# A change to a kernel

A Trainium2 kernel in Tile for eight cores. Each change is traced through the code before it is run; then its result is given, and at the end why.

## The reference

~~~python
import numpy as np
import jax
import jax.numpy as jnp
def _softmax(x, axis=-1):
    return jax.nn.softmax(x, axis=axis)
def _gelu(x):
    return jax.nn.gelu(x, approximate=True)
def _silu(x):
    return jax.nn.silu(x)
def _sigmoid(x):
    return jax.nn.sigmoid(x)
def _layernorm(x, axis=-1, eps=1e-05):
    m = jnp.mean(x, axis=axis, keepdims=True)
    v = jnp.var(x, axis=axis, keepdims=True)
    return (x - m) / jnp.sqrt(v + eps)
def _scatter_add(tgt, idx, src, axis=0):
    return tgt.at[idx].add(src)
def _segment_sum(src, seg, n):
    return jax.ops.segment_sum(src, seg, n)
kernel_name = 'mk_sandwich_d1_jaxref_r4_e679bc'
def setup_float32(seed: int=0):
    np.random.seed(seed)
    _w = jnp.asarray
    def _L0_attn_setup():
        import jax, jax.numpy as jnp
        import numpy as np
        HIDDEN = 512
        N_HEADS = 16
        HEAD_DIM = HIDDEN // N_HEADS
        BATCH = 2
        SEQ = 512
        key = jax.random.key(0)
        ks = jax.random.split(key, 9)
        std = HIDDEN ** (-0.5)
        inp = {'hidden_states': jax.random.normal(ks[0], (BATCH, SEQ, HIDDEN), dtype=jnp.float32), 'q_w': jax.random.normal(ks[1], (HIDDEN, HIDDEN), dtype=jnp.float32) * std, 'k_w': jax.random.normal(ks[2], (HIDDEN, HIDDEN), dtype=jnp.float32) * std, 'v_w': jax.random.normal(ks[3], (HIDDEN, HIDDEN), dtype=jnp.float32) * std, 'o_w': jax.random.normal(ks[4], (HIDDEN, HIDDEN), dtype=jnp.float32) * std, 'q_b': jnp.zeros((HIDDEN,), dtype=jnp.float32), 'k_b': jnp.zeros((HIDDEN,), dtype=jnp.float32), 'v_b': jnp.zeros((HIDDEN,), dtype=jnp.float32), 'o_b': jnp.zeros((HIDDEN,), dtype=jnp.float32)}
        return inp
    _L0_attn_in = _L0_attn_setup()
    def _L0_ffn_setup():
        import jax, jax.numpy as jnp
        import numpy as np
        HIDDEN = 512
        INTER = 2048
        BATCH, LOCAL_SEQ = (2, 1024)
        key = jax.random.key(0)
        k1, k2, k3 = jax.random.split(key, 3)
        h_shard = jax.random.normal(k1, (BATCH, LOCAL_SEQ, HIDDEN), dtype=jnp.float32)
        w_gate_up = jax.random.normal(k2, (2 * INTER, HIDDEN), dtype=jnp.float32) * 0.02
        w_down = jax.random.normal(k3, (HIDDEN, INTER), dtype=jnp.float32) * 0.02
        return {'h_shard': h_shard, 'w_gate_up': w_gate_up, 'w_down': w_down}
    _L0_ffn_in = _L0_ffn_setup()
    _d = {'L0_attn_hidden_states': _L0_attn_in['hidden_states'], 'L0_attn_q_w': _L0_attn_in['q_w'], 'L0_attn_k_w': _L0_attn_in['k_w'], 'L0_attn_v_w': _L0_attn_in['v_w'], 'L0_attn_o_w': _L0_attn_in['o_w'], 'L0_attn_q_b': _L0_attn_in['q_b'], 'L0_attn_k_b': _L0_attn_in['k_b'], 'L0_attn_v_b': _L0_attn_in['v_b'], 'L0_attn_o_b': _L0_attn_in['o_b'], 'L0_ffn_w_gate_up': _L0_ffn_in['w_gate_up'], 'L0_ffn_w_down': _L0_ffn_in['w_down']}
    _x0 = _d['L0_attn_hidden_states']
    _d['L0_attn_hidden_states'] = jax.random.normal(jax.random.fold_in(jax.random.key(0), 1), (2, 1024, 512), dtype=_x0.dtype)
    del _x0
    return _d
def reference_float32(L0_attn_hidden_states, L0_attn_q_w, L0_attn_k_w, L0_attn_v_w, L0_attn_o_w, L0_attn_q_b, L0_attn_k_b, L0_attn_v_b, L0_attn_o_b, L0_ffn_w_gate_up, L0_ffn_w_down):
    def _L0_attn_ref(hidden_states, q_w, k_w, v_w, o_w, q_b, k_b, v_b, o_b):
        import jax, jax.numpy as jnp
        import numpy as np
        HIDDEN = 512
        N_HEADS = 16
        HEAD_DIM = HIDDEN // N_HEADS
        BATCH = 2
        SEQ = 512
        b, s, _ = hidden_states.shape
        def proj(w, bias):
            y = hidden_states @ w.T + bias
            return y.reshape(b, s, N_HEADS, HEAD_DIM).transpose(0, 2, 1, 3)
        q = proj(q_w, q_b)
        k = proj(k_w, k_b)
        v = proj(v_w, v_b)
        scale = 1.0 / jnp.sqrt(jnp.float32(HEAD_DIM))
        scores = jnp.einsum('bhqd,bhkd->bhqk', q, k) * scale
        qi = jnp.arange(s)[:, None]
        ki = jnp.arange(s)[None, :]
        scores = jnp.where(ki > qi, -jnp.inf, scores)
        attn = jax.nn.softmax(scores.astype(jnp.float32), axis=-1).astype(q.dtype)
        out = jnp.einsum('bhqk,bhkd->bhqd', attn, v)
        out = out.transpose(0, 2, 1, 3).reshape(b, s, HIDDEN)
        return out @ o_w.T + o_b
    def _L0_ffn_ref(h_shard, w_gate_up, w_down):
        import jax, jax.numpy as jnp
        import numpy as np
        HIDDEN = 512
        INTER = 2048
        BATCH, LOCAL_SEQ = (2, 1024)
        batch, local_seq, hidden = h_shard.shape
        gate_up = jnp.einsum('bsh,oh->bso', h_shard, w_gate_up)
        gate, up = jnp.split(gate_up, 2, axis=-1)
        h = jax.nn.silu(gate) * up
        out = jnp.einsum('bsi,hi->bsh', h, w_down)
        return out
    x = L0_attn_hidden_states
    x = x + _layernorm(_L0_attn_ref(_layernorm(x, axis=-1), L0_attn_q_w, L0_attn_k_w, L0_attn_v_w, L0_attn_o_w, L0_attn_q_b, L0_attn_k_b, L0_attn_v_b, L0_attn_o_b), axis=-1)
    x = x + _layernorm(_L0_ffn_ref(_layernorm(x, axis=-1), L0_ffn_w_gate_up, L0_ffn_w_down), axis=-1)
    return x
_drawn_inputs = setup_float32
def setup_float32(seed=0):
    import zlib
    import numpy as np
    out = dict(_drawn_inputs(seed))
    spreads = {'L0_attn_q_b': (0.0, 0.1),
     'L0_attn_k_b': (0.0, 0.1),
     'L0_attn_v_b': (0.0, 0.1),
     'L0_attn_o_b': (0.0, 0.1)}
    factors = {}
    for name, (base, spread) in spreads.items():
        noise = np.random.default_rng([zlib.crc32(name.encode()), seed]).standard_normal(out[name].shape)
        drawn = base * np.exp(spread * noise) if base else spread * noise
        out[name] = jnp.asarray(drawn.astype(out[name].dtype))
    for name, factor in factors.items():
        out[name] = (out[name] * factor).astype(out[name].dtype)
    return out
def setup_inputs():
    return {k: jnp.asarray(v).astype(jnp.bfloat16) for k, v in setup_float32(0).items()}
def reference(**inputs):
    out = reference_float32(**{k: v.astype(jnp.float32) for k, v in inputs.items()})
    return jax.tree.map(lambda v: v.astype(jnp.bfloat16), out)
~~~

## The kernel

This version passes the check below.

~~~python
from concourse import mybir, bass
from concourse.libnrt import PhysicalAddress, get_dma_mask_from_physical, logical_to_physical_core_id
ET = mybir.EngineType
ALU = mybir.AluOpType
AF = mybir.ActivationFunctionType
BF = mybir.dt.bfloat16
F32 = mybir.dt.float32
EPS = 1e-5
SCALE = 1.0 / (32.0 ** 0.5)
GROUPS = [list(range(8))]
def input_shard_spec():
    r8 = ("core_a", "core_b", "hbm")
    j4 = ("core_b", "hbm")
    return {
        "L0_attn_hidden_states": ("core_a", None, None),
        "L0_attn_q_w": (j4, None),
        "L0_attn_k_w": (j4, None),
        "L0_attn_v_w": (j4, None),
        "L0_attn_q_b": (j4,),
        "L0_attn_k_b": (j4,),
        "L0_attn_v_b": (j4,),
        "L0_attn_o_w": (r8, None),
        "L0_ffn_w_gate_up": (r8, None),
        "L0_ffn_w_down": (None, r8),
    }
def peer_of(arm, rank):
    base = arm.logical - arm.logical % 8
    ph = logical_to_physical_core_id(base + rank, node_id_4=arm.node_id_4, trn_type="TRN2")
    return ph, PhysicalAddress.from_phys(ph)
def kernel(tc, ins, outs):
    nc = tc.nc
    x_in = ins["L0_attn_hidden_states"]
    out = outs[0]
    with (
        tc.sbuf_pool(name="const", bufs=1) as cp,
        tc.sbuf_pool(name="work", bufs=2) as wp,
        tc.sbuf_pool(name="pp", bufs=12) as ppool,
        tc.psum_pool(name="big", bufs=2) as big,
        tc.psum_pool(name="acc", bufs=1) as accp,
        tc.manual_schedule(),
    ):
        xt = cp.tile([128, 8, 512], BF, name="xt")
        xown = cp.tile([128, 2, 512], BF, name="xown")
        xs = cp.tile([128, 2, 512], BF, name="xs")
        wq_raw = cp.tile([128, 3, 512], BF, name="wq_raw")
        o_raw = cp.tile([64, 512], BF, name="o_raw")
        gu_raw = cp.tile([128, 4, 512], BF, name="gu_raw")
        d_raw = cp.tile([128, 4, 256], BF, name="d_raw")
        qb = cp.tile([128, 1], BF, name="qb")
        kb = cp.tile([128, 1], BF, name="kb")
        qb32 = cp.tile([128, 1], F32, name="qb32")
        kb32 = cp.tile([128, 1], F32, name="kb32")
        vb = cp.tile([128, 128], BF, name="vb")
        ob = cp.tile([1, 512], BF, name="ob")
        ident = cp.tile([128, 128], BF, name="ident")
        trim = cp.tile([128, 128], BF, name="trim")
        ones = cp.tile([128, 128], BF, name="ones")
        onesj = cp.tile([128, 4, 32], BF, name="onesj")
        sel = cp.tile([128, 4, 4, 32], BF, name="sel")
        eps = cp.tile([128, 1], F32, name="eps")
        mhalf = cp.tile([128, 4], F32, name="mhalf")
        wqkvT = cp.tile([128, 3, 4, 128], BF, name="wqkvT")
        wa_snd = cp.tile([128, 256 + 1024], BF, name="wa_snd")
        wa = cp.tile([128, 8, 256 + 1024], BF, name="wa")
        wb_snd = cp.tile([128, 1024], BF, name="wb_snd")
        wbf = cp.tile([128, 8, 1024], BF, name="wbf")
        d_snd = cp.tile([128, 1024], BF, name="d_snd")
        wdf = cp.tile([128, 8, 1024], BF, name="wdf")
        o_snd = wa_snd[:, :256].rearrange("p (h c) -> p h c", h=4)
        wo = wa[:, :, :256].rearrange("p r (h c) -> p r h c", h=4)
        wgu = [w.rearrange("p r (q h c) -> p q r h c", q=2, h=4) for w in (wa[:, :, 256:], wbf[:])]
        wd = wdf[:].rearrange("p r (b h) -> p r b h", b=2)
        xnT = [cp.tile([128, 4, 4, 128], BF, name=f"xnT{t}") for t in range(2)]
        qT = [cp.tile([128, 512], BF, name=f"qT{t}") for t in range(2)]
        kT = [cp.tile([128, 512], BF, name=f"kT{t}") for t in range(2)]
        vv = [cp.tile([128, 4, 128], BF, name=f"vv{t}") for t in range(2)]
        at_snd = [cp.tile([128, 4, 128], BF, name=f"at_snd{t}") for t in range(2)]
        at_rcv = [cp.tile([128, 4, 128], BF, name=f"at_rcv{t}") for t in range(2)]
        fin = [[cp.tile([128, 256], BF, name=f"fin{t}{c}") for c in range(2)] for t in range(2)]
        fall = [[[cp.tile([128, 4, 256], BF, name=f"fall{t}{c}{b}") for b in range(2)] for c in range(2)] for t in range(2)]
        xv = x_in[0].rearrange("(n p) f -> p n f", p=128)
        guv = ins["L0_ffn_w_gate_up"].rearrange("(a p) h -> p a h", p=128)
        for n in range(4):
            nc.sync.dma_start(out=xt[:, n], in_=xv[:, n])
        for n in (0, 1):
            nc.sync.dma_start(out=wq_raw[:, n, :], in_=ins[f"L0_attn_{'qkv'[n]}_w"][:, :])
        nc.sync.dma_start(out=gu_raw[:, 0:2], in_=guv[:, 0:2])
        nc.sync.dma_start(out=o_raw[:], in_=ins["L0_attn_o_w"][:, :])
        for n in (4, 6):
            nc.sync.dma_start(out=xt[:, n : n + 2], in_=xv[:, n : n + 2])
        nc.sync.dma_start(out=wq_raw[:, 2, :], in_=ins["L0_attn_v_w"][:, :])
        nc.sync.dma_start(out=qb[:], in_=ins["L0_attn_q_b"].rearrange("(p o) -> p o", o=1))
        nc.sync.dma_start(out=kb[:], in_=ins["L0_attn_k_b"].rearrange("(p o) -> p o", o=1))
        nc.sync.dma_start(out=vb[:], in_=ins["L0_attn_v_b"].rearrange("(o f) -> o f", o=1).to_broadcast([128, 128]))
        nc.sync.dma_start(out=gu_raw[:, 2:4], in_=guv[:, 2:4])
        nc.sync.dma_start(out=d_raw[:], in_=ins["L0_ffn_w_down"].rearrange("(a p) i -> p a i", p=128))
        nc.sync.dma_start(out=ob[:], in_=ins["L0_attn_o_b"].rearrange("(o f) -> o f", o=1))
        pid = nc.sync.partition_id()
        xo = x_in[0].rearrange("(t k p) f -> k p t f", t=2, k=4, p=128)
        nc.sync.dma_start(out=xown[:], in_=xo[bass.ds(pid % 4, 1)].rearrange("k p t f -> p (k t) f"))
        nc.vector.memset(ones[:], 1.0)
        nc.vector.memset(mhalf[:], -0.5)
        nc.vector.memset(eps[:], EPS)
        nc.scalar.preload_act_table_set("exp_and_others")
        nc.gpsimd.memset(ident[:], 0.0)
        nc.gpsimd.affine_select(out=ident[:], in_=ident[:], compare_op=ALU.not_equal, fill=1.0, base=0, pattern=[[-1, 128]], channel_multiplier=1)
        nc.gpsimd.memset(trim[:], 1.0)
        nc.gpsimd.affine_select(out=trim[:], in_=trim[:], compare_op=ALU.is_ge, fill=0.0, base=0, pattern=[[1, 128]], channel_multiplier=-1)
        nc.gpsimd.memset(sel[:], 0.0)
        nc.gpsimd.affine_select(out=sel[:], in_=sel[:], compare_op=ALU.not_equal, fill=1.0, base=0, pattern=[[-1, 4], [-32, 4], [0, 32]], channel_multiplier=1)
        nc.gpsimd.memset(onesj[:], 0.0)
        for j in range(4):
            nc.gpsimd.memset(onesj[:].rearrange("p j (a b) -> p j a b", b=4)[:, j, :, j], 1.0)
        def warm_up(tile, n):
            for _ in range(n):
                nc.tensor.matmul(tile, ones[:], ones[:].unsqueeze(1).to_broadcast([128, 4, 128]), start=True, stop=True)
        def stats(src, tag):
            st = wp.tile([128, 6], F32, name=f"st_{tag}")
            mv = wp.tile([128, 2], F32, name=f"mv_{tag}")
            rs = wp.tile([128, 1], F32, name=f"rs_{tag}")
            ve = wp.tile([128, 1], F32, name=f"ve_{tag}")
            nc.vector.bn_stats(st[:], src)
            nc.vector.bn_aggr(mv[:], st[:])
            nc.vector.tensor_scalar(ve[:], mv[:, 1:2], EPS, None, ALU.add)
            nc.gpsimd.tensor_tensor(rs[:], ve[:], mhalf[:, 0:1], ALU.pow)
            return mv, rs
        def transposes(srcs, width, tag="big"):
            pt = (big if tag == "big" else accp).tile([128, 8, 128], BF, name="pt", tag=tag)
            for i, s in enumerate(srcs):
                nc.tensor.transpose(pt[:, i, :width], s, ident[: s.shape[0], : s.shape[0]])
            return pt[:, : len(srcs), :width]
        def exchange_attention(cc, t, sem):
            for arm in tc.SwitchCoreId([ET.Pool], n=128):
                r = arm.logical % 8
                tr = []
                for k in range(4):
                    _, pa = peer_of(arm, r // 4 * 4 + k)
                    tr.append(bass.RemoteDMATransfer(
                        dma_engine_mask=0xF << (4 * k), srcs=[at_snd[t][:, k]],
                        dsts=[bass.Dst(at_rcv[t][:, r % 4], rid=pa.rid, pnc=pa.pnc, write_sem=sem.sem)]))
                cc.remote_dma_fused(tr)
            cc.wait_inc(sem, 16, acquire=[at_rcv[t][:]])
        def to_rank0(cc, t, sems):
            for arm in tc.SwitchCoreId([ET.Pool], n=128):
                r = arm.logical % 8
                ph, pa = peer_of(arm, 0)
                mask = get_dma_mask_from_physical(int(arm) % 128, ph)
                for c in range(2):
                    sem = sems[(2 * (r // 4) + c) % len(sems)].sem
                    cc.remote_dma_fused([bass.RemoteDMATransfer(
                        dma_engine_mask=mask, srcs=[fin[t][c][:]],
                        dsts=[bass.Dst(fall[t][c][r // 4][:, r % 4], rid=pa.rid, pnc=pa.pnc, write_sem=sem)])])
                if r == 0:
                    n = [sum(get_dma_mask_from_physical(peer_of(arm, 4 * b + k)[0], ph).bit_count() for k in range(4)) for b in range(2)]
                    if len(sems) == 1:
                        cc.wait_inc(sems[0], 2 * sum(n), acquire=[f[:] for fc in fall[t] for f in fc])
                    else:
                        for c in range(2):
                            for b in range(2):
                                cc.wait_inc(sems[2 * b + c], n[b], acquire=[fall[t][c][b][:]])
        st0 = cp.tile([128, 8, 6], F32, name="st0")
        mv0 = cp.tile([128, 8, 2], F32, name="mv0")
        ve0 = cp.tile([128, 8], F32, name="ve0")
        rs0 = cp.tile([128, 8], F32, name="rs0")
        junk = cp.tile([128, 512], BF, name="junk")
        ex2 = cp.tile([128, 8], F32, name="ex2")
        msq = cp.tile([128, 8], F32, name="msq")
        xns = cp.tile([128, 8, 512], BF, name="xns")
        with tc.collective(replica_groups=GROUPS, shared_outs=[t[:] for t in (wa, wbf, wdf, *at_rcv, *fall[0][0], *fall[0][1])], sems=6) as cc:
            s_wa, s_at0, s_wb, s_wd, s_at1, s_out = cc.sems
            wt = big.tile([128, 512], F32, name="wt", tag="big")
            warm_up(wt[:], 9)
            def ln0_sums(n):
                nc.scalar.activation(junk[:], xt[:, n, :], AF.Identity, scale=1.0 / 512, accum_out=mv0[:, n, 0:1])
                nc.scalar.activation(junk[:], xt[:, n, :], AF.Square, scale=512.0 ** -0.5, accum_out=ex2[:, n : n + 1])
            def ln0_small(n):
                nc.vector.tensor_tensor(msq[:, n : n + 1], mv0[:, n, 0:1], mv0[:, n, 0:1], ALU.mult)
                nc.vector.scalar_tensor_tensor(ve0[:, n : n + 1], ex2[:, n : n + 1], EPS, msq[:, n : n + 1], ALU.add, ALU.subtract)
            def ln0_stats(n):
                nc.vector.bn_stats(st0[:, n, :], xt[:, n, :])
            def ln0_aggr(n):
                nc.vector.bn_aggr(mv0[:, n, :], st0[:, n, :])
            def ln0_eps(a, b):
                nc.vector.tensor_scalar(ve0[:, a:b], mv0[:, a:b, 1], EPS, None, ALU.add)
            def ln0_pow(a, b):
                nc.gpsimd.tensor_tensor(rs0[:, a:b], ve0[:, a:b], mhalf[:, : b - a], ALU.pow)
            def ln0_apply(n):
                nc.vector.tensor_scalar(xns[:, n, :], xt[:, n, :], mv0[:, n, 0:1], rs0[:, n : n + 1], ALU.subtract, ALU.mult)
            def ln0_turn(n, tag, copy):
                pt = transposes([xns[:, n + j, 128 * i : 128 * i + 128] for j in range(2) for i in range(4)], 128, tag)
                copy(xnT[n // 4][:, n % 4 : n % 4 + 2].rearrange("p j h f -> p (j h) f"), pt)
            def attn_weight(i, tag, copy):
                copy(wqkvT[:, i], transposes([wq_raw[:, i, 128 * h : 128 * h + 128] for h in range(4)], 128, tag))
            def gate_up_weight(g, tag):
                pt = transposes([gu_raw[:, 2 * g + q, 128 * h : 128 * h + 128] for q in range(2) for h in range(4)], 128, tag)
                return lambda copy: copy((wb_snd[:] if g else wa_snd[:, 256:]).rearrange("p (q c) -> p q c", c=128), pt)
            def down_weight(tag):
                pt = transposes([d_raw[:, a, 128 * b : 128 * b + 128] for b in range(2) for a in range(4)], 128, tag)
                nc.vector.tensor_copy(d_snd[:].rearrange("p (a f) -> p a f", f=128), pt)
            pqs = {}
            def proj(i, t, tag, engine, hs=range(4)):
                if 0 in hs:
                    pqs[i, t] = accp.tile([128, 512], F32, name=f"pq{i}", tag=tag)
                pq = pqs[i, t]
                for h in hs:
                    nc.tensor.matmul(pq[:], wqkvT[:, i, h, :], xnT[t][:, :, h, :], start=h == 0, stop=h == 3)
                if 3 in hs:
                    proj_out(i, t, engine)
            def late_queries(j0, j1, tag):
                pk = accp.tile([128, 512], F32, name="pk", tag=tag)
                c = slice(128 * j0, 128 * j1)
                for h in range(4):
                    nc.tensor.matmul(pk[:, c], wqkvT[:, 0, h, :], xnT[1][:, j0:j1, h, :], start=h == 0, stop=h == 3)
                nc.vector.tensor_scalar(qT[1][:, c], pk[:, c], qb32[:], None, ALU.add)
            def first_keys(j0, j1, tag):
                pk = accp.tile([128, 512], F32, name="pk", tag=tag)
                c = slice(128 * j0, 128 * j1)
                for h in range(4):
                    nc.tensor.matmul(pk[:, c], wqkvT[:, 1, h, :], xnT[0][:, j0:j1, h, :], start=h == 0, stop=h == 3)
                nc.vector.tensor_scalar(kT[0][:, c], pk[:, c], kb32[:], None, ALU.add)
            def proj_out(i, t, engine):
                if engine is None:
                    return
                pq = pqs[i, t]
                dst, bias = ((qT, qb32), (kT, kb32))[i]
                if engine is nc.scalar:
                    nc.scalar.activation(dst[t][:], pq[:], AF.Identity, bias=bias[:])
                else:
                    nc.vector.tensor_scalar(dst[t][:], pq[:], bias[:], None, ALU.add)
            pvs = {}
            def val(t, js):
                if 0 in js:
                    pvs[t] = accp.tile([128, 4, 128], F32, name="pv", tag=("po1", "ps0")[t])
                for j in js:
                    for h in range(4):
                        nc.tensor.matmul(pvs[t][:, j, :], xnT[t][:, j, h, :], wqkvT[:, 2, h, :], start=h == 0, stop=h == 3)
            def val_out(t):
                nc.vector.tensor_tensor(vv[t][:], pvs[t][:], vb[:].unsqueeze(1).to_broadcast([128, 4, 128]), ALU.add)
            steps = [(0, kts) for kts in ([0], [1], [2, 3])] + [(1, kts) for kts in ([0], [1], [2], [3], [4], [5], [6, 7])]
            accs = {}
            probs = {}
            def spans(step):
                t, kts = steps[step]
                at = 0
                for kt in kts:
                    j0 = max(0, kt - 4 * t)
                    w = 512 - 128 * j0
                    yield kt, j0, at, w
                    at += w
            def score(step, pr):
                t, kts = steps[step]
                sc = big.tile([128, 2, 512], F32, name="sc", tag="big")
                for kt, j0, at, w in spans(step):
                    for hh in range(2):
                        h = 2 * pr + hh
                        nc.tensor.matmul(sc[:, hh, at : at + w], kT[kt // 4][32 * h : 32 * h + 32, 128 * (kt % 4) : 128 * (kt % 4) + 128],
                                         qT[t][32 * h : 32 * h + 32, 128 * j0 :], start=True, stop=True)
                pt = ppool.tile([128, 2, 512], BF, name="P")
                nc.scalar.activation(pt[:, :, : at + w], sc[:, :, : at + w], AF.Exp, scale=SCALE)
                probs[step, pr] = pt
            def masks(step):
                t, kts = steps[step]
                for pr in range(2):
                    for kt, j0, at, w in spans(step):
                        if kt >= 4 * t:
                            p = probs[step, pr][:, :, at : at + 128]
                            if t:
                                nc.vector.tensor_tensor(p, p, trim[:].unsqueeze(1).to_broadcast([128, 2, 128]), ALU.mult)
                            else:
                                nc.gpsimd.affine_select(out=p, in_=p, compare_op=ALU.is_ge, fill=0.0, base=0, pattern=[[0, 2], [1, 128]], channel_multiplier=-1)
            def values(step):
                t, kts = steps[step]
                if kts[0] == 0:
                    accs[t] = (accp.tile([128, 512], F32, name="po", tag=f"po{t}"), accp.tile([128, 128], F32, name="ps", tag=f"ps{t}"))
                po, ps = accs[t]
                for kt, j0, at, w in spans(step):
                    for h in range(4):
                        nc.tensor.matmul(po[32 * h : 32 * h + 32, 128 * j0 :], vv[kt // 4][:, kt % 4, 32 * h : 32 * h + 32], probs[step, h // 2][:, h % 2, at : at + w],
                                         start=kt == 0, stop=kt == 4 * t + 3)
            def row_sums(step):
                t, kts = steps[step]
                po, ps = accs[t]
                for kt, j0, at, w in spans(step):
                    for j in range(j0, 4):
                        for h in range(4):
                            nc.tensor.matmul(ps[32 * h : 32 * h + 32, :], onesj[:, j, :], probs[step, h // 2][:, h % 2, at + 128 * (j - j0) : at + 128 * (j - j0) + 128],
                                             start=kt == 0 and j == 0, stop=kt == 4 * t + 3 and j == 3)
            def attend(step, *between):
                for pr in range(2):
                    score(step, pr)
                    for call in between[pr] if pr < len(between) else ():
                        call()
                if step < 3:
                    masks(step)
            def do(f, *args):
                return lambda: f(*args)
            recs = {}
            def invert(t):
                po, ps = accs[t]
                rec = wp.tile([128, 128], BF, name="rec")
                pc = wp.tile([128, 512], F32, name="pc")
                nc.scalar.copy(pc[:], po[:])
                with nc.allow_low_precision("probabilities are bf16"):
                    nc.vector.reciprocal(rec[:], ps[:])
                recs[t] = rec, pc
                check(t)
            flags = {}
            counts = {}
            def check(t):
                rec, _ = recs[t]
                cl = wp.tile([128, 128], BF, name="cl")
                eq = wp.tile([128, 128], BF, name="eq")
                counts[t] = wp.tile([128, 1], BF, name="cnt")
                nc.vector.tensor_scalar(cl[:], rec[:], 1e-20, 1e20, ALU.max, ALU.min)
                with nc.allow_low_precision("counts up to 128 are exact"):
                    nc.vector.scalar_tensor_tensor(eq[:], cl[:], 0.0, rec[:], ALU.add, ALU.is_equal, accum_out=counts[t][:])
            def decide(t):
                tot = accp.tile([128, 1], F32, name="tot", tag=f"ps{t}")
                nc.tensor.matmul(tot[:], ones[:], counts[t][:], start=True, stop=True)
                flag = cp.tile([128, 1], mybir.dt.int32, name=f"flag{t}")
                nc.vector.tensor_scalar(flag[:], tot[:], 16383.5, None, ALU.is_lt)
                flags[t] = flag
            def fallback(t):
                unsafe = nc.values_load(flags[t][0:1, 0:1], min_val=0, max_val=1)
                with tc.If(unsafe > 0, preferred_fallthrough_block=False):
                    bias = xns[:, 0:4, :]
                    nc.gpsimd.memset(bias, 0.0)
                    nc.gpsimd.affine_select(out=bias, in_=bias, compare_op=ALU.is_ge, fill=-3e38, base=0, pattern=[[128, 4], [-1, 512]], channel_multiplier=1)
                    heads = wp.tile([128, 4], F32, name="heads", bufs=1)
                    nc.vector.memset(heads[:], 0.0)
                    for h in range(4):
                        nc.vector.memset(heads[32 * h : 32 * h + 32, h : h + 1], 1.0)
                    att = recs[t][1]
                    nc.vector.memset(att[:], 0.0)
                    with tc.For_i(0, 4) as j:
                        with tc.For_i(0, 4) as h:
                            mine = heads[:, bass.ds(h, 1)]
                            qm = wp.tile([128, 128], BF, name="qm", bufs=1)
                            nc.vector.tensor_scalar(qm[:], qT[t][:, bass.ds(j * 128, 128)], mine, None, ALU.mult)
                            ss = wp.tile([128, 2, 512], F32, name="ss", bufs=1)
                            for g in range(t + 1):
                                sc = accp.tile([128, 512], F32, name="sc_s", tag=f"po{t}")
                                nc.tensor.matmul(sc[:], qm[:], kT[g][:], start=True, stop=True)
                                if g == t:
                                    nc.vector.tensor_tensor(ss[:, g, :], sc[:], bias[:, bass.ds(j, 1), :].rearrange("p a k -> p (a k)"), ALU.add)
                                else:
                                    nc.vector.tensor_copy(ss[:, g, :], sc[:])
                            sv = ss[:, : t + 1].rearrange("p g k -> p (g k)")
                            mx = wp.tile([128, 1], F32, name="mx", bufs=1)
                            sm = wp.tile([128, 1], F32, name="sm", bufs=1)
                            pr = wp.tile([128, 8, 128], BF, name="pr_s", bufs=1)
                            pf = pr[:, : 4 * t + 4].rearrange("p i k -> p (i k)")
                            nc.vector.tensor_reduce(mx[:], sv, mybir.AxisListType.X, ALU.max)
                            nc.vector.tensor_scalar(mx[:], mx[:], -SCALE, None, ALU.mult)
                            nc.scalar.activation(pf, sv, AF.Exp, bias=mx[:], scale=SCALE, accum_out=sm[:])
                            nc.vector.reciprocal(sm[:], sm[:])
                            nc.vector.tensor_scalar(pf, pf, sm[:], None, ALU.mult)
                            pt = accp.tile([128, 8, 128], BF, name="pt_s", tag=f"ps{t}")
                            pts = wp.tile([128, 8, 128], BF, name="pts", bufs=1)
                            for i in range(4 * t + 4):
                                nc.tensor.transpose(pt[:, i, :], pr[:, i, :], ident[:])
                            nc.vector.tensor_copy(pts[:, : 4 * t + 4], pt[:, : 4 * t + 4])
                            o = accp.tile([128, 128], F32, name="o_s", tag=f"po{t}")
                            for i in range(4 * t + 4):
                                nc.tensor.matmul(o[:], vv[i // 4][:, i % 4, :], pts[:, i, :], start=i == 0, stop=i == 4 * t + 3)
                            aj = att[:, bass.ds(j * 128, 128)]
                            nc.vector.scalar_tensor_tensor(aj, o[:], mine, aj, ALU.mult, ALU.add)
                    nc.vector.tensor_copy(at_snd[t][:].rearrange("p j f -> p (j f)"), att[:])
            def normalize(t):
                rec, pc = recs[t]
                rb = accp.tile([128, 4, 128], F32, name="rb", tag=f"ps{t}")
                for j in range(4):
                    nc.tensor.matmul(rb[:, j, :], sel[:, j].rearrange("p h d -> p (h d)"), rec[:], start=True, stop=True)
                nc.vector.tensor_tensor(at_snd[t][:].rearrange("p j f -> p (j f)"), pc[:], rb[:].rearrange("p j f -> p (j f)"), ALU.mult)
            mvx = cp.tile([128, 2, 2], F32, name="mvx")
            vxe = cp.tile([128, 2], F32, name="vxe")
            def own_stats():
                for t in range(2):
                    st = wp.tile([128, 6], F32, name="st_x")
                    nc.vector.bn_stats(st[:], xown[:, t, :])
                    nc.vector.bn_aggr(mvx[:, t, :], st[:])
                nc.vector.tensor_scalar(vxe[:], mvx[:, :, 1], EPS, None, ALU.add)
            def post_steps(t):
                po = accp.tile([128, 512], F32, name="pop", tag=f"po{t}")
                nc.tensor.matmul(po[:], ones[0:1, :], ob[:], start=True, stop=False)
                yield
                for k in range(4):
                    nc.tensor.matmul(po[:], at_rcv[t][:, k, :], wo[:, :, k, :], start=False, stop=k == 3)
                    if k == 1:
                        yield
                mv1, rs1 = stats(po[:], "b")
                cj = wp.tile([128, 512], F32, name="cj")
                cov = wp.tile([128, 1], F32, name="cov")
                nc.vector.scalar_tensor_tensor(cj[:], po[:], mv1[:, 0:1], xs[:, t, :], ALU.subtract, ALU.mult, accum_out=cov[:])
                yield
                ve = wp.tile([128, 1], F32, name="ve_c")
                rs2 = wp.tile([128, 1], F32, name="rs_c")
                c1 = wp.tile([128, 1], F32, name="c1")
                m2 = wp.tile([128, 1], F32, name="m2")
                nc.vector.scalar_tensor_tensor(ve[:], mv1[:, 1:2], rs1[:], cov[:], ALU.mult, ALU.add)
                nc.vector.tensor_tensor(c1[:], mv1[:, 0:1], rs1[:], ALU.mult)
                nc.vector.scalar_tensor_tensor(ve[:], ve[:], rs1[:], vxe[:, t : t + 1], ALU.mult, ALU.add)
                nc.gpsimd.tensor_tensor(rs2[:], ve[:], mhalf[:, 0:1], ALU.pow)
                nc.vector.tensor_tensor(m2[:], c1[:], mvx[:, t, 0:1], ALU.add)
                xr = wp.tile([128, 512], F32, name="xr")
                nc.vector.scalar_tensor_tensor(xr[:], po[:], rs1[:], xown[:, t, :], ALU.mult, ALU.add)
                yield
                xn = wp.tile([128, 512], BF, name="xn2")
                nc.vector.tensor_scalar(xn[:], xr[:], m2[:], rs2[:], ALU.subtract, ALU.mult)
                yield
                xn2T = wp.tile([128, 4, 128], BF, name="xn2T")
                pt = transposes([xn[:, 128 * i : 128 * i + 128] for i in range(4)], 128, f"po{t}")
                nc.vector.tensor_copy(xn2T[:], pt)
                x1 = wp.tile([128, 512], F32, name="x1")
                nc.gpsimd.tensor_scalar(x1[:], xr[:], c1[:], None, ALU.subtract)
                yield x1, xn2T
            acts = {}
            def gate_up(t, xn2T, p, tags=None, mid=(), hold=False):
                if p == 0:
                    acts[t] = wp.tile([128, 4, 4, 128], BF, name="act")
                if tags:
                    gu = [accp.tile([128, 4, 128], F32, name=f"pg{u}", tag=tag)[:] for u, tag in enumerate(tags)]
                else:
                    pg = big.tile([128, 2, 4, 128], F32, name="pg", tag="big")
                    gu = [pg[:, u] for u in range(2)]
                for u in range(2):
                    for rr in range(4):
                        for h in range(4):
                            nc.tensor.matmul(gu[u][:, rr, :], wgu[p // 2][:, p % 2, 4 * u + rr, h, :], xn2T[:, h, :], start=h == 0, stop=h == 3)
                    if u == 0:
                        for call in mid:
                            call()
                sg = wp.tile([128, 4, 128], F32, name="sg")
                nc.scalar.activation(sg[:], gu[0], AF.Tanh, scale=0.5)
                gus[t, p] = gu, sg
                if not hold:
                    activate(t, p)
            gus = {}
            def activate(t, p):
                gu, sg = gus[t, p]
                hg = wp.tile([128, 4, 128], F32, name="hg")
                nc.vector.scalar_tensor_tensor(hg[:], sg[:], 1.0, gu[0], ALU.add, ALU.mult)
                nc.vector.scalar_tensor_tensor(acts[t][:, p], hg[:], 0.5, gu[1], ALU.mult, ALU.mult)
            def down(t, x1, between=lambda p: None):
                act = acts[t]
                pd = [accp.tile([128, 256], F32, name=f"pd{c}", tag=f"{n}{t}") for c, n in enumerate(("po", "ps"))]
                st = wp.tile([128, 2, 6], F32, name="st_d")
                for i, (ps_, c) in enumerate((((0, 1, 2), 0), ((0, 1, 2), 1), ((3,), 0), ((3,), 1))):
                    for p in ps_:
                        for rr in range(4):
                            it = 4 * rr + p
                            nc.tensor.matmul(pd[c][:], act[:, p, rr, :], wd[:, it // 2, it % 2, 256 * c : 256 * c + 256], start=p + rr == 0, stop=p + rr == 6)
                    if ps_ == (3,):
                        nc.vector.bn_stats(st[:, c, :], pd[c][:])
                    between(i)
                mv = wp.tile([128, 2], F32, name="mv_d")
                rs = wp.tile([128, 1], F32, name="rs_d")
                nc.vector.bn_aggr(mv[:], st[:].rearrange("p c s -> p (c s)"))
                if t:
                    nc.scalar.activation(rs[:], mv[:, 1:2], AF.Sqrt, bias=eps[:])
                else:
                    ve = wp.tile([128, 1], F32, name="ve_d")
                    nc.vector.tensor_scalar(ve[:], mv[:, 1:2], EPS, None, ALU.add)
                    nc.gpsimd.tensor_tensor(rs[:], ve[:], mhalf[:, 0:1], ALU.pow)
                y = wp.tile([128, 2, 256], F32, name="y")
                def center(c):
                    nc.vector.tensor_scalar(y[:, c, :], pd[c][:], mv[:, 0:1], None, ALU.subtract)
                if t:
                    center(0)
                    nc.vector.reciprocal(rs[:], rs[:])
                def finish(c):
                    nc.vector.scalar_tensor_tensor(fin[t][c][:], y[:, c, :], rs[:], x1[:, 256 * c : 256 * c + 256], ALU.mult, ALU.add)
                for c, f in ((0, finish), (1, center), (1, finish)) if t else ((0, center), (1, center), (0, finish), (1, finish)):
                    f(c)
            def fill(tag, n):
                warm_up(accp.tile([128, 512], F32, name="fill", tag=tag)[:], n)
            ln0_sums(2)
            ln0_stats(0)
            ln0_stats(1)
            ln0_aggr(0)
            ln0_aggr(1)
            ln0_eps(0, 2)
            ln0_pow(0, 2)
            attn_weight(0, "po0", nc.scalar.copy)
            attn_weight(1, "ps0", nc.scalar.copy)
            ln0_stats(3)
            ln0_small(2)
            ln0_aggr(3)
            ln0_eps(3, 4)
            ln0_pow(2, 4)
            gate_up_weight(0, "po1")(nc.scalar.copy)
            ln0_apply(0)
            ln0_apply(1)
            ln0_turn(0, "big", nc.scalar.copy)
            ln0_apply(2)
            ln0_apply(3)
            ln0_stats(4)
            ln0_turn(2, "big", nc.vector.tensor_copy)
            nc.vector.tensor_copy(qb32[:], qb[:])
            nc.vector.tensor_copy(kb32[:], kb[:])
            attn_weight(2, "ps1", nc.scalar.copy)
            ln0_sums(5)
            nc.vector.tensor_copy(o_snd, transposes([o_raw[:, 128 * h : 128 * h + 128] for h in range(4)], 64, "ps0"))
            cc.remote_dma_broadcast_einops(wa[:], wa_snd[:], remote_sem=s_wa, repeat="R p f -> S p R f")
            cc.wait_inc(s_wa, 16, acquire=[wa[:]])
            ln0_stats(6)
            ln0_stats(7)
            proj(0, 0, "po0", nc.scalar)
            first_keys(0, 1, "po1")
            for n in (4, 6, 7):
                ln0_aggr(n)
            ln0_small(5)
            ln0_eps(4, 5)
            ln0_pow(4, 6)
            ln0_eps(6, 8)
            ln0_pow(6, 8)
            first_keys(1, 4, "ps0")
            for n in range(4, 8):
                ln0_apply(n)
            attend(0, [], [do(val, 0, (0, 1, 2, 3)), do(val_out, 0)])
            attend(1, [do(ln0_turn, 4, "ps0", nc.vector.tensor_copy)], [do(ln0_turn, 6, "po0", nc.vector.tensor_copy)])
            attend(2, [do(late_queries, 0, 2, "ps1"), do(late_queries, 2, 4, "ps0")], [do(values, 0)])
            for t in range(2):
                nc.gpsimd.tensor_scalar(xs[:, t, :], xown[:, t, :], 2.0 / 512, None, ALU.mult)
            attend(3, [do(row_sums, 0), do(values, 1), do(row_sums, 1)], [do(values, 2), do(row_sums, 2), do(invert, 0)])
            post = post_steps(0)
            made = []
            def step_post():
                made.append(next(post))
            score(4, 0)
            proj(1, 1, "ps1", None, (0, 1))
            score(4, 1)
            put_wb = gate_up_weight(1, "po1")
            decide(0)
            score(5, 0)
            normalize(0)
            proj(1, 1, "ps1", None, (2, 3))
            fallback(0)
            exchange_attention(cc, 0, s_at0)
            score(5, 1)
            proj_out(1, 1, nc.vector)
            put_wb(nc.vector.tensor_copy)
            cc.remote_dma_broadcast_einops(wbf[:], wb_snd[:], remote_sem=s_wb, repeat="R p f -> S p R f")
            cc.wait_inc(s_wb, 16, acquire=[wbf[:]])
            down_weight("ps0")
            own_stats()
            step_post()
            cc.remote_dma_broadcast_einops(wdf[:], d_snd[:], remote_sem=s_wd, repeat="R p f -> S p R f")
            cc.wait_inc(s_wd, 16, acquire=[wdf[:]])
            attend(6, [step_post], [step_post])
            attend(7, [do(values, 3), do(row_sums, 3)], [do(val, 1, (0, 1)), step_post])
            attend(8, [do(val, 1, (2, 3)), step_post], [do(values, 4), do(row_sums, 4)])
            val_out(1)
            score(9, 0)
            step_post()
            state0 = made[-1]
            values(5)
            row_sums(5)
            masks(7)
            score(9, 1)
            gate_up(0, state0[1], 0, ("po0", "ps0"), [do(masks, 8), do(masks, 9)])
            for step in (6, 7, 8, 9):
                values(step)
                row_sums(step)
            invert(1)
            gate_up(0, state0[1], 1, hold=True)
            decide(1)
            normalize(1)
            gate_up(0, state0[1], 2, mid=[do(fallback, 1), do(exchange_attention, cc, 1, s_at1), do(activate, 0, 1)])
            post = post_steps(1)
            made = []
            step_post()
            step_post()
            step_post()
            gate_up(0, state0[1], 3, mid=[step_post, step_post])
            def during(p):
                if p == 1:
                    step_post()
            down(0, state0[0], between=during)
            to_rank0(cc, 0, [s_out])
        with tc.collective(replica_groups=GROUPS, shared_outs=[f[:] for fc in fall[1] for f in fc], sems=4) as cc:
            for p in range(4):
                gate_up(1, made[-1][1], p, ("po0", "ps0") if p == 2 else None)
            nc.scalar.activation(junk[:, 0:1], eps[:], AF.Sqrt)
            down(1, made[-1][0])
            to_rank0(cc, 1, cc.sems)
        ov = out.rearrange("b (t j p) (c f) -> t c b p j f", t=2, j=4, p=128, c=2)
        for t in range(2):
            with tc.If(pid == 0):
                for c in range(2):
                    for b in range(2):
                        nc.sync.dma_start(out=ov[t, c, b], in_=fall[t][c][b][:])
~~~

## The check

Each version is built for the chip and then run in the instruction-level simulator with its race detector on. The run must end, and the outputs must be finite and agree with the reference within bounds. A version can fail by a data race, a semaphore race, a deadlock, NaN or inf, wrong values, a read of memory that it has not written, or a refusal by the build. The simulator fills memory that was never written with NaN and refuses most reads of bytes that still belong to an earlier tile. Tile gives a tile its slot at its first write; tiles of one tag take their slots in the order in which the code first writes them, while other ready work may be reordered; a deadlock over slots is found when the kernel is built. The race detector takes semaphore waits and drains, with what follows from them, as order. Queue order serves between TensorE's matmuls and transposes, except in the row-tile case below; on another engine it does not order a compute instruction's write after an earlier compute instruction's read, whatever the distance. It also counts as data races, when nothing orders them, two engines on one PSUM bank and 32-partition quadrant, reads included; two matmuls from different row tiles of one tiling mode into one bank and quadrant; and two Pool instructions in which different Q7 cores both read or both write the same 16 partitions, the cores being counted from each operand's start partition. A wait on an engine's compute instruction covers its earlier compute instructions. Most reads of SBUF or PSUM bytes last written under another tensor's name are refused, padding included.

## Change 1, to the kernel above

~~~diff
--- before.py
+++ after.py
@@ -51,7 +51,7 @@
         qb32 = cp.tile([128, 1], F32, name="qb32")
         kb32 = cp.tile([128, 1], F32, name="kb32")
         vb = cp.tile([128, 128], BF, name="vb")
-        ob = cp.tile([1, 512], BF, name="ob")
+        ob = cp.tile([128, 512], BF, name="ob")
         ident = cp.tile([128, 128], BF, name="ident")
         trim = cp.tile([128, 128], BF, name="trim")
         ones = cp.tile([128, 128], BF, name="ones")
@@ -78,6 +78,7 @@
         at_rcv = [cp.tile([128, 4, 128], BF, name=f"at_rcv{t}") for t in range(2)]
         fin = [[cp.tile([128, 256], BF, name=f"fin{t}{c}") for c in range(2)] for t in range(2)]
         fall = [[[cp.tile([128, 4, 256], BF, name=f"fall{t}{c}{b}") for b in range(2)] for c in range(2)] for t in range(2)]
+        nc.vector.memset(ob[:], 0.0)
         xv = x_in[0].rearrange("(n p) f -> p n f", p=128)
         guv = ins["L0_ffn_w_gate_up"].rearrange("(a p) h -> p a h", p=128)
         for n in range(4):
@@ -94,7 +95,7 @@
         nc.sync.dma_start(out=vb[:], in_=ins["L0_attn_v_b"].rearrange("(o f) -> o f", o=1).to_broadcast([128, 128]))
         nc.sync.dma_start(out=gu_raw[:, 2:4], in_=guv[:, 2:4])
         nc.sync.dma_start(out=d_raw[:], in_=ins["L0_ffn_w_down"].rearrange("(a p) i -> p a i", p=128))
-        nc.sync.dma_start(out=ob[:], in_=ins["L0_attn_o_b"].rearrange("(o f) -> o f", o=1))
+        nc.sync.dma_start(out=ob[0:1, :], in_=ins["L0_attn_o_b"].rearrange("(o f) -> o f", o=1))
         pid = nc.sync.partition_id()
         xo = x_in[0].rearrange("(t k p) f -> k p t f", t=2, k=4, p=128)
         nc.sync.dma_start(out=xown[:], in_=xo[bass.ds(pid % 4, 1)].rearrange("k p t f -> p (k t) f"))
@@ -315,7 +316,7 @@
                 with nc.allow_low_precision("counts up to 128 are exact"):
                     nc.vector.scalar_tensor_tensor(eq[:], cl[:], 0.0, rec[:], ALU.add, ALU.is_equal, accum_out=counts[t][:])
             def decide(t):
-                tot = accp.tile([128, 1], F32, name="tot", tag=f"ps{t}")
+                tot = accp.tile([128, 1], F32, name="tot", tag=f"po{t}")
                 nc.tensor.matmul(tot[:], ones[:], counts[t][:], start=True, stop=True)
                 flag = cp.tile([128, 1], mybir.dt.int32, name=f"flag{t}")
                 nc.vector.tensor_scalar(flag[:], tot[:], 16383.5, None, ALU.is_lt)
@@ -366,12 +367,15 @@
                             aj = att[:, bass.ds(j * 128, 128)]
                             nc.vector.scalar_tensor_tensor(aj, o[:], mine, aj, ALU.mult, ALU.add)
                     nc.vector.tensor_copy(at_snd[t][:].rearrange("p j f -> p (j f)"), att[:])
+            rbs = {}
+            def spread(t):
+                rec, pc = recs[t]
+                rbs[t] = accp.tile([128, 4, 128], F32, name="rb", tag=f"ps{t}")
+                for j in range(4):
+                    nc.tensor.matmul(rbs[t][:, j, :], sel[:, j].rearrange("p h d -> p (h d)"), rec[:], start=True, stop=True)
             def normalize(t):
                 rec, pc = recs[t]
-                rb = accp.tile([128, 4, 128], F32, name="rb", tag=f"ps{t}")
-                for j in range(4):
-                    nc.tensor.matmul(rb[:, j, :], sel[:, j].rearrange("p h d -> p (h d)"), rec[:], start=True, stop=True)
-                nc.vector.tensor_tensor(at_snd[t][:].rearrange("p j f -> p (j f)"), pc[:], rb[:].rearrange("p j f -> p (j f)"), ALU.mult)
+                nc.vector.tensor_tensor(at_snd[t][:].rearrange("p j f -> p (j f)"), pc[:], rbs[t][:].rearrange("p j f -> p (j f)"), ALU.mult)
             mvx = cp.tile([128, 2, 2], F32, name="mvx")
             vxe = cp.tile([128, 2], F32, name="vxe")
             def own_stats():
@@ -382,7 +386,8 @@
                 nc.vector.tensor_scalar(vxe[:], mvx[:, :, 1], EPS, None, ALU.add)
             def post_steps(t):
                 po = accp.tile([128, 512], F32, name="pop", tag=f"po{t}")
-                nc.tensor.matmul(po[:], ones[0:1, :], ob[:], start=True, stop=False)
+                k = 128 if t else 1
+                nc.tensor.matmul(po[:], ones[:k, :], ob[:k, :], start=True, stop=False)
                 yield
                 for k in range(4):
                     nc.tensor.matmul(po[:], at_rcv[t][:, k, :], wo[:, :, k, :], start=False, stop=k == 3)
@@ -434,13 +439,16 @@
                 nc.scalar.activation(sg[:], gu[0], AF.Tanh, scale=0.5)
                 gus[t, p] = gu, sg
                 if not hold:
+                    half(t, p)
                     activate(t, p)
             gus = {}
+            hgs = {}
+            def half(t, p):
+                gu, sg = gus[t, p]
+                hgs[t, p] = wp.tile([128, 4, 128], F32, name="hg")
+                nc.vector.scalar_tensor_tensor(hgs[t, p][:], sg[:], 1.0, gu[0], ALU.add, ALU.mult)
             def activate(t, p):
-                gu, sg = gus[t, p]
-                hg = wp.tile([128, 4, 128], F32, name="hg")
-                nc.vector.scalar_tensor_tensor(hg[:], sg[:], 1.0, gu[0], ALU.add, ALU.mult)
-                nc.vector.scalar_tensor_tensor(acts[t][:, p], hg[:], 0.5, gu[1], ALU.mult, ALU.mult)
+                nc.vector.scalar_tensor_tensor(acts[t][:, p], hgs[t, p][:], 0.5, gus[t, p][0][1], ALU.mult, ALU.mult)
             def down(t, x1, between=lambda p: None):
                 act = acts[t]
                 pd = [accp.tile([128, 256], F32, name=f"pd{c}", tag=f"{n}{t}") for c, n in enumerate(("po", "ps"))]
@@ -520,6 +528,7 @@
             attend(0, [], [do(val, 0, (0, 1, 2, 3)), do(val_out, 0)])
             attend(1, [do(ln0_turn, 4, "ps0", nc.vector.tensor_copy)], [do(ln0_turn, 6, "po0", nc.vector.tensor_copy)])
             attend(2, [do(late_queries, 0, 2, "ps1"), do(late_queries, 2, 4, "ps0")], [do(values, 0)])
+            own_stats()
             for t in range(2):
                 nc.gpsimd.tensor_scalar(xs[:, t, :], xown[:, t, :], 2.0 / 512, None, ALU.mult)
             attend(3, [do(row_sums, 0), do(values, 1), do(row_sums, 1)], [do(values, 2), do(row_sums, 2), do(invert, 0)])
@@ -530,10 +539,11 @@
             score(4, 0)
             proj(1, 1, "ps1", None, (0, 1))
             score(4, 1)
+            spread(0)
+            decide(0)
+            normalize(0)
             put_wb = gate_up_weight(1, "po1")
-            decide(0)
             score(5, 0)
-            normalize(0)
             proj(1, 1, "ps1", None, (2, 3))
             fallback(0)
             exchange_attention(cc, 0, s_at0)
@@ -543,19 +553,23 @@
             cc.remote_dma_broadcast_einops(wbf[:], wb_snd[:], remote_sem=s_wb, repeat="R p f -> S p R f")
             cc.wait_inc(s_wb, 16, acquire=[wbf[:]])
             down_weight("ps0")
-            own_stats()
             step_post()
             cc.remote_dma_broadcast_einops(wdf[:], d_snd[:], remote_sem=s_wd, repeat="R p f -> S p R f")
             cc.wait_inc(s_wd, 16, acquire=[wdf[:]])
             attend(6, [step_post], [step_post])
             attend(7, [do(values, 3), do(row_sums, 3)], [do(val, 1, (0, 1)), step_post])
-            attend(8, [do(val, 1, (2, 3)), step_post], [do(values, 4), do(row_sums, 4)])
-            val_out(1)
+            score(8, 0)
+            val(1, (2, 3))
+            step_post()
+            score(8, 1)
             score(9, 0)
+            values(4)
+            row_sums(4)
             step_post()
             state0 = made[-1]
             values(5)
             row_sums(5)
+            val_out(1)
             masks(7)
             score(9, 1)
             gate_up(0, state0[1], 0, ("po0", "ps0"), [do(masks, 8), do(masks, 9)])
@@ -563,15 +577,17 @@
                 values(step)
                 row_sums(step)
             invert(1)
-            gate_up(0, state0[1], 1, hold=True)
+            gate_up(0, state0[1], 1, mid=[do(spread, 1)], hold=True)
             decide(1)
             normalize(1)
-            gate_up(0, state0[1], 2, mid=[do(fallback, 1), do(exchange_attention, cc, 1, s_at1), do(activate, 0, 1)])
+            gate_up(0, state0[1], 2, mid=[do(fallback, 1), do(exchange_attention, cc, 1, s_at1), do(half, 0, 1), do(activate, 0, 1)], hold=True)
+            half(0, 2)
             post = post_steps(1)
             made = []
             step_post()
             step_post()
             step_post()
+            activate(0, 2)
             gate_up(0, state0[1], 3, mid=[step_post, step_post])
             def during(p):
                 if p == 1:
~~~

### Trace

1. The diff, in order.
 - `ob` grows from [1, 512] to [128, 512] BF. A VectorE memset zeroes it, and the DMA now fills only `ob[0:1, :]`.
 - `decide`: `tot` moves from tag `ps{t}` to `po{t}`.
 - `normalize` is split: `spread` writes `rb` (tag `ps{t}`) and keeps it in `rbs`. `normalize` keeps the multiply.
 - `post_steps`: the bias matmul uses k = 128 rows for t=1 and 1 row for t=0.
 - `activate` is split: `half` writes `hg` and keeps it in `hgs`. `activate` keeps the second operation.
 - `own_stats()` moves from after `down_weight` to after `attend(2)`.
 - `spread(0)`, `decide(0)`, `normalize(0)` run after `score(4, 1)`, before `gate_up_weight(1, "po1")`.
 - `attend(8)` is opened out. `values(4)`/`row_sums(4)` follow `score(9, 0)`, and `val_out(1)` follows `row_sums(5)`.
 - `spread(1)` goes inside `gate_up(0, ., 1)`. `gate_up(0, ., 2)` is held, with `half(0, 2)` after it and `activate(0, 2)` after three `step_post` calls.

2. `ob`. Does any row reach TensorE unwritten? `nc.vector.memset(ob[:], 0.0)` covers all 128 rows, and the DMA later overwrites row 0. Tile tracks that write after write, so the DMA waits for the memset. That memset waits on nothing, so the Sync queue cannot stall. For t=1, out = sum over 128 rows of 1·ob[p] = ob[0] + 127 zeros, the same bias. Per-partition bytes stay at 1024.

3. Bias matmul. `k` is later rebound by `for k in range(4)`. Does the generator use a stale value? The only uses of the first `k` come before the loop, and the loop sets its own. For t=0, `ones[:1, :]` is the old operand. For t=1 all five matmuls have K=128, so they share one row position. start=True is on the bias only and stop is at k == 3, so there is one group in the bank.

4. Bank tags for t=0. `accs[0]` holds po0 and ps0; `invert(0)` reads po by `nc.scalar.copy(pc[:], po[:])` and ps by the reciprocal.
 - `spread(0)` takes ps0 after the reciprocal has read it, which its `rec` operand needs anyway.
 - `decide(0)` takes po0 after the copy. `tot` is read by the `is_lt` operation that makes the flag, then released.
 - `normalize(0)` reads rb. Next on ps0: `pt_s` in the fallback, then `down_weight("ps0")`. Next on po0: `sc_s`/`o_s`, then `pop`.
 Is a tile needed after a later one on its tag is first written? `rb` is last read in `normalize(0)`, before `fallback(0)`; `tot` is last read inside `decide`. Neither is.

5. Could `decide(0)` in its new place block in a ring? Its matmul waits for `counts[0]`, made by VectorE in `check(0)`, issued in `attend(3)`. Everything VectorE has before that comes from earlier PE work, plus xown from DMA. No ring appears. `put_wb` on po1 follows; po1's former tile is the pv of `val(0)`, read by `val_out(0)`.

6. `own_stats`: it reads xown, loaded by the last Sync DMA before the collective, which depends on nothing computed. It writes `mvx` and `vxe`, whose readers are in the fourth step of `post_steps`, later still. xs on Pool only reads the same xown.

7. Fallback values. Does `fallback(0)` lose to the earlier `normalize(0)`? Both write `at_snd[0]`, in the order normalize, then fallback, before `exchange_attention`. `att = recs[t][1]` overwrites pc after normalize has read it.

8. Opened `attend(8)`. Step 8 is (1, [5]) and step 9 is (1, [6, 7]). P tiles have index 2·step+pr with 12 slots:
 - P(8,0) is 16 and needs 4 (step 2), free long before.
 - P(9,0) is 18 and needs 6 (step 3, pair 0). P(9,1) is 19 and needs 7. `values(3)` and `row_sums(3)` are issued in `attend(7)`, so both are released by earlier PE work.
 So delaying `values(4)` past `score(9, 0)` frees no needed slot too late: P 8 and 9 would only be wanted by indices 20 and 21, which do not exist.

9. Does the scores' order put different row tiles in one bank together? `score` gives hh=0 and hh=1 separate 2 KiB banks, and within a bank h is fixed. `score(9, 0)` reuses the slot of `score(8, 0)` only after the Exp has read it, so a wait separates rows 64.. or 0.. of the two uses.

10. `val_out(1)` late. Who needs `vv[1]` first? `values` uses `vv[kt // 4]`; steps 4 and 5 have kt 1 and 2, hence `vv[0]`. `values(7)`, kt = 4, comes inside `for step in (6, 7, 8, 9)`, after `val_out(1)`. pv sits in ps0 (from `attend(7)`). The next ps0 tile is the gate_up p=0 pair ("po0", "ps0"), after `val_out(1)`. Between them, `step_post` uses only po0. The `step_post` count for post 0 is 1 + 2 + 1 + 1 + 1 = 6 yields, and the sixth gives `state0`.

11. t=1 tags. `spread(1)` writes ps1 after the reciprocal of `invert(1)`; `tot` takes po1 after the pc copy. `normalize(1)` reads rb, then `fallback(1)` uses po1 and ps1. `pop` for t=1 takes po1 last. All are in written order, with last readers earlier.

12. Held gate_up. "big" has two slots of 4 KiB (two banks each). p=0 uses acc tags. p=1 takes one slot, p=2 the other.
 - In mid of p=2, `half(0, 1)` and `activate(0, 1)` read p=1's pg, freeing it; `gus[0, 1]` was set when p=1 returned.
 - p=3 takes p=1's slot. p=2's slot is freed by `activate(0, 2)`, before p=3 is issued.
 - `sg`, 2 slots: p2 needs p0's, read by `half(0, 0)`; p3 needs p1's, read by `half(0, 1)`.
 - `hg`, 2 slots, by its name as `acts` and `counts` are: p2 needs p0's, read by `activate(0, 0)`; p3 needs p1's, read by `activate(0, 1)`.
 No slot waits on something later.

13. Is every act block written once before `down(0)`? p0 and p3 via `half` + `activate`, p1 in mid, p2 after the third `step_post`: yes. In `half(0, 2)` VectorE reads the bank that ScalarE's Tanh reads. The Trainium skill's PSUM page counts two engines reading one bank and quadrant as a collision, but `half` takes `sg[:]`, the Tanh's output, so it waits for it.

14. VectorE operands: `half` has SBUF sg and PSUM gu[0]; `activate` has SBUF hg and PSUM gu[1]; `normalize` has SBUF pc and PSUM rb. Each has one PSUM tensor, the limit the Trainium skill gives. TensorE operands of `spread` are unchanged SBUF tiles.

15. post(1) steps: three, then two in p=3's mid, then `during(1)`: six yields. The second collective reads `made[-1]`. Semaphores, exchanges and their acquire lists are untouched.

16. Weighing: no fault was found. The riskiest new access is the held p=2 pair in "big" across post 1's first steps; `activate(0, 2)` before `gate_up(0, state0[1], 3, ...)` closes it. Next is `val_out(1)` late, closed by `values(7)` coming after it. The version is forecast to pass.

Verdict before the run: it passes the check (chance of passing: 92 in 100).

### Result

The version passed the check.

## Why change 1 passed

A near version gave wrong values:

~~~text
AssertionError: relative error 4.809063e-01 > 2e-2
assert 0.4809062686522626 < 0.02
~~~

From that version to this one:

~~~diff
--- before.py
+++ after.py
@@ -79,4 +79,5 @@
         fin = [[cp.tile([128, 256], BF, name=f"fin{t}{c}") for c in range(2)] for t in range(2)]
         fall = [[[cp.tile([128, 4, 256], BF, name=f"fall{t}{c}{b}") for b in range(2)] for c in range(2)] for t in range(2)]
+        nc.vector.memset(ob[:], 0.0)
         xv = x_in[0].rearrange("(n p) f -> p n f", p=128)
         guv = ins["L0_ffn_w_gate_up"].rearrange("(a p) h -> p a h", p=128)
@@ -109,5 +110,4 @@
         nc.gpsimd.memset(sel[:], 0.0)
         nc.gpsimd.affine_select(out=sel[:], in_=sel[:], compare_op=ALU.not_equal, fill=1.0, base=0, pattern=[[-1, 4], [-32, 4], [0, 32]], channel_multiplier=1)
-        nc.gpsimd.memset(ob[:], 0.0)
         nc.gpsimd.memset(onesj[:], 0.0)
         for j in range(4):
~~~

The place most easily broken is the bias row. `ob` now has 128 rows, and for t=1 the matmul sums all of them through `ones[:k, :]` with k = 128, so row 0 must hold the bias and the other 127 rows zero. That needs the zeroing write to come before the load. `nc.vector.memset(ob[:], 0.0)` stands ahead of the loads, and `nc.sync.dma_start(out=ob[0:1, :], ...)` overwrites row 0 afterwards. Both writes overlap on row 0, so their code order is the order kept.

The near version had `nc.gpsimd.memset(ob[:], 0.0)` after that DMA. The later memset covers row 0 too and erases the bias. Both halves of the tokens then lose it, since t=0 reads row 0 alone and t=1 reads a sum of zeros. The result is finite and ordered but wrong, which fits "relative error 4.809063e-01 > 2e-2"; the message names no tensor, but those lines are the only difference. The deciding rule comes from the code: of two overlapping writes the later one remains.

The other risks close as well: the held p=2 pair leaves "big" by `activate(0, 2)` before p=3, and `val_out(1)` precedes `values(7)`, the first reader of `vv[1]`.

On a chip. No chip run of this version is shown, and a pass in the simulator leaves that open.

The trace in hindsight. The forecast was right. Step 2 decided it: memset over all rows, then the DMA into row 0, and 127 zeros added. Step 9 is false at "rows 64.. or 0..": `score(8, 0)` and `score(9, 0)` both have pr = 0, so heads 0 and 1, rows 0 and 32, with one head per bank; the separation it claims is not needed there. Step 11 is false at "`pop` for t=1 takes po1 last": the transposes of `post_steps(1)` and `pd0` of `down(1)` take po1 after it. Step 5 is too narrow at "Everything VectorE has before that comes from earlier PE work, plus xown from DMA": `ln0_stats` reads `xt` and `val_out(0)` reads `vb`, both loaded by DMA, and `ln0_apply` takes `rs0` from Pool; none of these waits on later work, so its finding of no ring stands. None of the three touches the outcome. The pass settles the open doubts on slots of `hg`, `sg` and "big", at the build, and on the late `val_out(1)`, in the simulator.

To carry over. When an operand is widened with zero padding so that a matmul sums all its rows, check that the zeroing of the whole tile is written before the load of the real row, because a later memset erases it without any race or NaN.
